# A change to a kernel

A Trainium2 kernel in raw Bass. Each change is traced through the code before it is run; then its result is given, and at the end why.

## The inputs

From the reference program:

~~~python
kernel_name = 'mk_adaln_ffn_d1_seqx_r4_7f282e'
_drawn_inputs = setup_inputs
def setup_inputs(seed: int=0):
    np.random.seed(seed)
    _w = jnp.asarray
    def _rec_inputs():
        import jax
        import jax.numpy as jnp
        _rk = jax.random.key(seed)
        x = -7.109e-05 + 0.9999 * jax.random.normal(jax.random.fold_in(_rk, 1), (32, 64, 1024), jnp.float32)
        _lenS = 64 - jax.random.randint(jax.random.fold_in(_rk, 7), (32,), 0, max(1, 64 // 4) + 1, jnp.int32)
        _lenS2 = 64 - jax.random.randint(jax.random.fold_in(_rk, 8), (32,), 0, max(1, 64 // 4) + 1, jnp.int32)
        itok_B_0_15 = jax.random.randint(jax.random.fold_in(_rk, 11), (32,), 0, 16, jnp.int32)
        return (x, itok_B_0_15)
    x, itok_B_0_15 = _rec_inputs()
    def _L0_cond_setup():
        import jax, jax.numpy as jnp
        import numpy as np
        B, C, T = (64, 64, 1024)
        S, D = (16, 64)
        key = jax.random.key(seed)
        k1, k2, k3 = jax.random.split(key, 3)
        x = jax.random.normal(k1, (B, C, T), dtype=jnp.float32)
        condition = jax.random.randint(k2, (B,), 0, S, dtype=jnp.int64)
        bound = float(np.sqrt(6.0 / C))
        weights = jax.random.uniform(k3, (S, C, D), dtype=jnp.float32, minval=-bound, maxval=bound)
        return {'x': x, 'condition': condition, 'weights': weights}
    _L0_cond_all = _L0_cond_setup()
    _L0_cond_in = {k: v for k, v in _L0_cond_all.items() if k in ('weights',)}
    del _L0_cond_all
    def _L0_ffn_setup():
        import jax, jax.numpy as jnp
        import numpy as np
        B, S, D, F = (4, 512, 1024, 4096)
        key = jax.random.key(seed)
        k = jax.random.split(key, 5)
        scale_in = 1.0 / np.sqrt(D)
        scale_out = 1.0 / np.sqrt(F)
        return {'input': jax.random.normal(k[0], (B, S, D), dtype=jnp.float32), 'inter_w': jax.random.normal(k[1], (D, F), dtype=jnp.float32) * scale_in, 'inter_b': jax.random.normal(k[2], (F,), dtype=jnp.float32) * 0.02, 'output_w': jax.random.normal(k[3], (F, D), dtype=jnp.float32) * scale_out, 'output_b': jax.random.normal(k[4], (D,), dtype=jnp.float32) * 0.02}
    _L0_ffn_all = _L0_ffn_setup()
    _L0_ffn_in = {k: v for k, v in _L0_ffn_all.items() if k in ('inter_w', 'inter_b', 'output_w', 'output_b')}
    del _L0_ffn_all
    return {'x': x, 'itok_B_0_15': itok_B_0_15, 'L0_cond_weights': _L0_cond_in['weights'], 'L0_ffn_inter_w': _L0_ffn_in['inter_w'], 'L0_ffn_inter_b': _L0_ffn_in['inter_b'], 'L0_ffn_output_w': _L0_ffn_in['output_w'], 'L0_ffn_output_b': _L0_ffn_in['output_b']}
def setup_inputs(seed=0):
    import zlib
    import numpy as np
    out = dict(_drawn_inputs(seed))
    spreads = {}
    factors = {'L0_ffn_inter_b': 5.585, 'L0_ffn_output_b': 3.976}
    for name, (base, spread) in spreads.items():
        noise = np.random.default_rng([zlib.crc32(name.encode()), seed]).standard_normal(out[name].shape)
        drawn = base * np.exp(spread * noise) if base else spread * noise
        out[name] = jnp.asarray(drawn.astype(out[name].dtype))
    for name, factor in factors.items():
        out[name] = (out[name] * factor).astype(out[name].dtype)
    return out
~~~

## The kernel

This version passes the check below. Parts that the changes do not touch are left out, as marked.

~~~python
from contextlib import ExitStack
import concourse.bass as bass
from concourse import mybir
F32 = mybir.dt.float32
F32R = mybir.dt.float32r
I32 = mybir.dt.int32
ALU = mybir.AluOpType
ACT = mybir.ActivationFunctionType
P = 128
BANK = 512
KIB = 1024
BASE = 1152
PRODUCTS = 7
FRESH = (0, 1, 5)
ROLE = (0, 1, 0, 1, 0, 1, 0)
RANK = 26
TARGETS = ((("10", 1),), (("01", 1),), (("30", -1),), (("00", 1), ("30", 1)), (("00", -1),),
           (("31", 1),), (("30", 1), ("31", 1)), (("21", -1),), (("01", -1),), (("31", -1),),
           (("20", -1), ("30", -1), ("31", -1)), (("30", -1),), (("10", 1), ("31", 1)), (), (("00", -1),), (("20", -1),),
           (("00", 1), ("01", 1), ("10", -1), ("11", -1)), (("01", -1), ("11", 1)), (("10", 1), ("11", 1)), (("21", 1),),
           (("20", 1),), (("00", -1), ("30", -1)), (("11", -1), ("21", 1)), (("11", -1), ("21", 1)), (("10", -1),),
           (("21", -1),))
FRESH2 = (0, 1, 6, 7, 8, 10, 17, 18, 19, 20, 21, 25)
P_PART = (0, 1, 15, 16, 4, None, 3, None, 5, None, 6, 7, None, None, 8, 6, 9, 10, 11, 12, None, 2, 13, 12, 14, 13)
Q_PART = (None, None, None, None, None, 0, None, 1, None, 2, 3, 4, 3, 5, None, 6, None, 3, 7, 8, 7, None, 7, None, None, 9)
P_PARTS, Q_PARTS = 17, 10
SUM_0 = (15, 16, 4)
SUM_2 = (3,)
BUFFER = (0, 1, 0, 0, 3, 0, 2, 0, 1, 2, 0, 6, 5, 2, 1, 4, 3, 0, 2, 5, 0, 3, 0, 2, 1, 0)
MIX = {2: 0, 3: 1, 6: 2, 5: 3, 7: 4, 9: 5, 10: 6, 11: 7, 13: 8, 17: 9, 14: 10, 18: 11, 20: 12, 21: 13, 22: 14, 23: 15, 24: 16, 25: 17}
B2_LATER = {"10": 12, "01": 8}
def adds(t):
    return 2 * sum(len(TARGETS[u]) for u in range(t + 1))
def build(nc, x, itok, cond_w, w1, b1, w2, b2, out):
    B, C, D = x.shape
    SETS = cond_w.shape[0]
    F = w1.shape[1]
    PER = P // C
    PASSES = 2
    TILES = B // PER // PASSES
    KB = D // P
    KH = KB // 2
    GROUP = 512
    NG = F // GROUP
    GROUPS = PASSES * NG
    CHUNKS = 2 * PRODUCTS
    S1STEPS = GROUPS * CHUNKS
    KS = NG
    RING = 3
    WARM = 11
    HRING = 5
    PAIRS = RANK * KS // 2
    TB = 4
    NPART = 10
# ... lines 55 to 60 left out
    p_mem = nc.dram_tensor("p_mem", [P_PARTS, NG // 2, P, 2, BANK], F32, kind="Internal").ap()
    q_mem = nc.dram_tensor("q_mem", [Q_PARTS, NG // 2, P, 2, BANK], F32, kind="Internal").ap()
    y_raw_mem = nc.dram_tensor("y_raw_mem", [KH, P, 4, BANK], F32, kind="Internal").ap()
    y_mem = nc.dram_tensor("y_mem", [PRODUCTS, P, 2, KH, BANK], F32, kind="Internal").ap()
    with ExitStack() as ctx:
        def at(name, kib, shape, dt=F32):
            return nc.alloc_sbuf_tensor_at(name, [P, *shape], dt, offset=BASE + int(kib * KIB))
        def sem(name):
            return ctx.enter_context(nc.semaphore(name))
        w2_buf = [at(f"w2_buf{i}", k, [KS, BANK]) for i, k in enumerate((0, 16, 32, 48, 96, 128, 200))]
        OUT = {b: at(f"out{b}", k, [TB, BANK]) for b, k in
# ... lines 72 to 80 left out
        c11, c12, c22, c21 = (at(n, 144 + 4 * i, [2, BANK]) for i, n in enumerate(("c11", "c12", "c22", "c21")))
        g11, g12, g22, g21 = (at(n, 184 + 4 * i, [2, BANK]) for i, n in enumerate(("g11", "g12", "g22", "g21")))
        x1 = [at(f"x1_{j}", k, [D]) for j, k in enumerate((128, 132, 136, 140, 156, 216, 200, 184))]
        lhs = [at(f"lhs{i}", 160 + 4 * i, [2, BANK], F32R) for i in range(RING)]
        rhs = [at(f"rhs{i}", 172 + 4 * i, [2, BANK], F32R) for i in range(RING)]
        s4_w, s1_w, s2_w = (at(n, 172 + 4 * i, [KH, 2 * P]) for i, n in enumerate(("s4_w", "s1_w", "s2_w")))
        x0 = at("x0", 172, [TILES, D])
        y1_stage = [at(f"y1_stage{i}", 188 + 4 * i, [KB, P]) for i in range(2)]
        h_raw = [at(f"h_raw{i}", k, [2, BANK]) for i, k in enumerate((112, 116, 120, 124, 216))]
        part = [at(f"part{i}", 200 + 2 * i, [BANK]) for i in range(NPART)]
        y1_in = at("y1_in", 184, [4, BANK])
        y1_out = [at(f"y1_out{i}", 192 + 4 * i, [2, BANK], F32R) for i in range(2)]
        cond_all = at("cond_all", 204, [SETS, C])[0:C]
        wdiag = at("wdiag", 208, [PASSES * TILES, P])
        b1_rows = at("b1_rows", 220, [P])
        b1_col = at("b1_col", 220.5, [F // P])
        itok_sb = at("itok_sb", 221, [B], I32)
        ones = at("ones", 96, [2 * P])
        table_ahead = at("table_ahead", 221.25, [8])
        ps = ctx.enter_context(nc.psum_tensor("ps", [P, 8, BANK], F32))
# ... lines 101 to 117 left out
        c11_kept, c12_kept, c21_kept, c22_kept = (sem(f"{n}_kept") for n in ("c11", "c12", "c21", "c22"))
        g11_kept, g22_kept = sem("g11_kept"), sem("g22_kept")
        part_kept = [sem(f"part_kept{i}") for i in range(NPART)]
        summed_0, summed_2 = sem("summed_0"), sem("summed_2")
# ... lines 122 to 136 left out
        s1_copied = sem("s1_copied")
        p5_copied = sem("p5_copied")
        s2_copied = sem("s2_copied")
        c11_gelu, c12_gelu, c21_gelu, c22_gelu = (sem(f"{n}_gelu") for n in ("c11", "c12", "c21", "c22"))
# ... lines 141 to 147 left out
        c11_added, c12_added, c22_added = (sem(f"{n}_added") for n in ("c11", "c12", "c22"))
        part_made = [sem(f"part_made{i}") for i in range(NPART)]
        part_begun = sem("part_begun")
# ... lines 151 to 155 left out
        def by_runs(columns):
            return columns.rearrange("p (b a) -> p a b", a=2)
        def runs(kept):
            return kept.rearrange("p (a b) -> p a b", a=2)
        def by_pairs(kept):
            return kept.rearrange("p (a b) -> p b a", a=2)
        def blk(b):
            return slice(b * P, (b + 1) * P)
        def step1(n, c):
            return n * CHUNKS + c
        def step2(t, q=0):
            return S1STEPS + t * KS + q
        def rhs_n(t, q=0):
            return t * KS + q
        def bank1(n, role, p):
            return 4 * (n % 2) + 2 * role + p
        def bank2(t, tb):
            return 4 * (t % 2) + tb
        def w1_part(n, c):
            i, p = divmod(c, 2)
            raw = w1_raw[n % 2]
            lo, hi = slice(p * P, (p + 1) * P), slice((2 + p) * P, (3 + p) * P)
            return (raw[:, 0:KH, lo], s1_w[:, :, lo], s2_w[:, :, lo], s4_w[:, :, lo],
                    raw[:, 0:KH, hi], raw[:, KH:KB, lo], raw[:, KH:KB, hi])[i]
        def split1(s, part):
            return lhs[s % RING][:, part, :].rearrange("p (k f) -> p k f", k=KH)
        def w2_part(t, q):
            return w2_buf[BUFFER[t]][:, q, :]
        def h_part(t, q):
            return h_raw[(t * KS + q) // 2 % HRING][:, q % 2, :]
        def summed(n):
            return P_PART[2 * n // KS] is not None and Q_PART[2 * n // KS] is not None
        def sums(n):
            return sum(summed(i) for i in range(n % HRING, n + 1, HRING))
        def blocks(n):
            return (c11, c12, c22, c21) if n < NG - 1 else (g11, g12, g22, g21)
        def kept(k, n):
            first, second = {4: (32, 16), 7: (16, 0), 8: (32, 0)}.get(k, (16, 16))
            return first * min(n, NG) + second * max(n - NG, 0)
        def wait_kept(engine, k, n):
            if n > NG and k == 8:
                engine.wait_ge(summed_0, 16 * len(SUM_0) * (n - NG))
            elif n > NG and k == 7:
                engine.wait_ge(summed_2, 16 * len(SUM_2) * (n - NG))
            elif n > 0:
                engine.wait_ge(part_kept[k], kept(k, n))
        def y1_item(n, c):
            slot = 6 * (n - 1) + c // 2 - 1
            kb, i = divmod(slot, PRODUCTS + 2)
            return kb * PRODUCTS + i - 2 if 0 < n < NG - 1 and c in range(2, CHUNKS, 2) and i >= 2 else None
        ALL_ACT, ALL_DVE = 10, 6
        BEHIND = (1, 1, 3, 3, 5, 5, 7, 9)
        def which(engine, i):
            return engine.value_load(itok_sb[0:1, i:i + 1], min_val=0, max_val=SETS - 1)
        def pick(i, number):
            j, s = divmod(i, PER)
            rows = slice(s * C, (s + 1) * C)
            return wdiag[rows, j:j + 1, rows], cond_all[:, bass.ds(number, 1), :]
        def out_of(dram, b):
            i, n = int(b[0]), int(b[1])
            return dram[i // 2, :, TB * (i % 2):TB * (i % 2 + 1), n * BANK:(n + 1) * BANK]
        ENDS = (slice(0, BANK // 2), slice(BANK // 2, BANK))
        LAST = RANK - 1
        ADDED = adds(LAST - 1)
        @block.sync
        def _(sp):
            def load_w1(n):
                i, g = n % 2, n % NG
                if n >= 2:
                    sp.wait_ge(lhs_lo, step1(n - 2, CHUNKS))
                for k in range(2):
                    cols = slice(0, GROUP)
                    if n == 0 and k == 0:
                        sp.dma_start(w1_raw[0][:, 0:KH, 0:2 * P], w1_v[:, 0:KH, 0:2 * P]).then_inc(a11_in, 16)
                        cols = slice(2 * P, GROUP)
                    sp.dma_start(w1_raw[i][:, k * KH:(k + 1) * KH, cols],
                                 w1_v[:, k * KH:(k + 1) * KH, g * GROUP + cols.start:g * GROUP + cols.stop]).then_inc(w1_in[i][k], 16)
            def keep(mem, i, n, tile, done):
                g = n % NG
                sp.dma_start(mem[i, g // 2, :, g % 2, :], tile).then_inc(done, 16)
            def keep_part(mem, i, n, k):
                sp.wait_ge(part_made[k], n + 1)
                keep(mem, i, n, part[k][:], part_kept[k])
            def keep_first(n, c):
                h11, h12, h22, h21 = blocks(n)
                if c == 0:
                    sp.wait_ge(c12_gelu, 2 * n + 2)
                    keep(p_mem, 13, n, h12[:, 1, :], c12_kept)
                    sp.wait_ge(c22_gelu, 2 * n + 2)
                    keep(p_mem, 14, n, h22[:, 1, :], c22_kept)
                if c == 1:
                    keep_part(p_mem, 0, n, 0)
                if c == 2:
                    sp.wait_ge(c11_gelu, 2 * n + 2)
                    keep(p_mem, 9, n, h11[:, 0, :], c11_kept)
                    keep(p_mem, 1, n, h11[:, 1, :], c11_kept)
                    keep_part(p_mem, 3, n, 8)
                    keep_part(p_mem, 16, n, 8)
                if c == 3:
                    keep_part(p_mem, 11, n, 2)
                    keep_part(p_mem, 8, n, 3)
                    sp.wait_ge(c21_gelu, 2 * n + 1)
                    keep(p_mem, 7, n, h21[:, 0, :], c21_kept)
                    keep_part(p_mem, 6, n, 9)
                if c == 4:
                    keep_part(p_mem, 12, n, 5)
                    keep_part(p_mem, 10, n, 1)
                    keep_part(p_mem, 2, n, 4)
                    keep_part(p_mem, 15, n, 4)
                if c == 5:
                    keep_part(p_mem, 4, n, 6)
                    keep_part(p_mem, 5, n, 7)
            def keep_second(n, c):
                if c == 0:
                    sp.wait_ge(c22_gelu, 2 * n + 2)
                    keep(q_mem, 0, n, g22[:, 1, :], g22_kept)
                    keep_part(q_mem, 4, n, 9)
                if c == 1:
                    keep_part(q_mem, 3, n, 0)
                if c == 2:
                    sp.wait_ge(c11_gelu, 2 * n + 2)
                    keep(q_mem, 9, n, g11[:, 1, :], g11_kept)
                if c == 3:
                    keep_part(q_mem, 5, n, 1)
                if c == 4:
                    keep_part(q_mem, 1, n, 2)
                    keep_part(q_mem, 7, n, 3)
                if c == 5:
                    keep_part(q_mem, 2, n, 5)
                    keep_part(q_mem, 8, n, 6)
                    keep_part(q_mem, 6, n, 4)
            def keep_y1(item):
                kb, i = divmod(item, PRODUCTS)
                sp.wait_ge(y1_split, item + 1)
                sp.dma_start(y_mem[i][:, :, kb, :], y1_out[item % 2][:].bitcast(F32)).then_inc(y1_kept[item % 2], 16)
                if i == PRODUCTS - 1 and kb + 1 < KH:
                    sp.dma_start(y1_in[:], y_raw_mem[kb + 1]).then_inc(y1_back, 16)
            def load_y(i):
                if i == 0:
                    for k in range(2):
                        sp.wait_ge(y1_kept[k], 16 * KH * PRODUCTS // 2)
                sp.wait_ge(step_done, step1(NG - 1, 2 * i + 2))
                sp.dma_start(y[i][:].bitcast(F32), y_mem[i]).then_inc(y_in[i], 16)
            def load_h(n):
                t, u = divmod(n, KS // 2)
                if n >= HRING:
                    sp.wait_ge(lhs_lo, step2(0, 2 * (n - HRING) + 2))
                mem, i = (p_mem, P_PART[t]) if P_PART[t] is not None else (q_mem, Q_PART[t])
                sp.dma_start(h_raw[n % HRING][:], mem[i, u]).then_inc(h_in[n % HRING], 16)
            def load_w2(z, b):
                r, n = int(b[0]), int(b[1])
                sp.dma_start(w2_buf[z][:], w2_v[r][:, :, n * BANK:(n + 1) * BANK]).then_inc(w2_in[z], 16)
            def load_x(b):
                sp.dma_start(OUT[b][:], out_of(x_tok, b)).then_inc(x_in[b], 16)
            def store(b):
                sp.dma_start(out_of(out_tok, b), OUT[b][:]).then_inc(out_done, 16)
            sp.dma_start(cond_all[:, 0:SETS // 2], cond_sets[:, 0:SETS // 2]).then_inc(cond_in, 16)
            for j in range(2):
                sp.dma_start(x0[:, j, 0:BANK], x_tok[0, :, j, 0:BANK]).then_inc(x0_half[j], 16)
                sp.dma_start(x0[:, j, BANK:D], x_tok[0, :, j, BANK:D]).then_inc(x0_in[j], 16)
            for j in range(2, TILES):
                sp.dma_start(x0[:, j, :], x_tok[0, :, j, :]).then_inc(x0_in[j], 16)
# ... lines 318 to 330 left out
            for n in range(GROUPS):
                for c in range(CHUNKS):
# ... lines 333 to 343 left out
                        keep_y1(y1_item(n, c))
                    if n == NG - 1 and c in range(4, CHUNKS, 2):
                        load_y(c // 2 - 2)
                    if n == NG and c in (0, 2):
                        load_y(5 + c // 2)
                    if n == GROUPS - 1:
                        if c == 2:
                            sp.wait_ge(lhs_lo, step1(n - 1, CHUNKS))
                            wait_kept(sp, 0, NG)
                            for i in range(HRING - 1):
                                load_h(i)
                        if c in (4, 6, 8):
                            sp.wait_ge(step_done, step1(n, c - 2))
                            load_w2(c // 2 - 2, ("20", "11", "10")[c // 2 - 2])
                        if c == 12:
                            sp.wait_ge(step_done, step1(n, c - 2))
                            load_x("10")
            for n in range(HRING - 1, PAIRS):
                if n == 4:
                    for c in range(4):
                        keep_second(GROUPS - 1, c)
                    sp.wait_ge(step_done, step1(GROUPS - 1, 8))
                    load_w2(3, "30")
                    sp.wait_ge(c11_kept, 32 * NG)
                    wait_kept(sp, 8, GROUPS)
                    wait_kept(sp, 9, GROUPS)
                if n == 5:
                    keep_second(GROUPS - 1, 4)
                if n == 6:
                    keep_second(GROUPS - 1, 5)
                if n == 7:
                    load_x("01")
                if n == 8:
                    for k in (1, 2, 3, 4, 5, 6, 7):
                        wait_kept(sp, k, NG)
                    for done in (c12_kept, c21_kept, c22_kept):
                        sp.wait_ge(done, 16 * NG)
                if n == 9:
                    sp.wait_ge(step_done, step1(GROUPS - 1, 12))
                    load_x("30")
                if n == 11:
                    load_x("00")
                if n == 13:
# ... lines 387 to 389 left out
                if n == 16:
                    sp.wait_ge(c11_gelu, 2 * GROUPS)
                    sp.wait_ge(c12_gelu, 2 * GROUPS)
                    sp.wait_ge(c22_gelu, 2 * GROUPS)
                    load_x("31")
                if n == 18:
                    sp.wait_ge(step_done, step1(GROUPS - 1, CHUNKS))
                    load_w2(4, "01")
                if n == 20:
                    for k in range(NPART):
                        wait_kept(sp, k, GROUPS)
                    sp.wait_ge(g11_kept, 16 * NG)
                    sp.wait_ge(g22_kept, 16 * NG)
                if n == 21:
                    sp.wait_ge(lhs_lo, step1(GROUPS - 1, CHUNKS))
                    load_w2(5, "21")
                if n == 26:
# ... lines 407 to 453 left out
        def _(pool):
            nc.gpsimd.memset(wdiag[0:C, :, C:P], 0.0).then_inc(wdiag_zero, 1)
            nc.gpsimd.memset(wdiag[C:P, :, 0:C], 0.0).then_inc(wdiag_zero, 1)
            pool.wait_ge(itok_in, 16)
            number = which(pool, 0)
            pool.wait_ge(cond_in, 32)
            for i in range(0, TILES * PER, 3):
                to, of = pick(i, which(pool, i) if i > 0 else number)
                nc.gpsimd.tensor_copy(to, of).then_inc(picked[0], 1)
            pool.wait_ge(picked[0], 6)
            def picks1(first_j, end_j):
                for i in range((TILES + first_j) * PER, (TILES + end_j) * PER):
                    to, of = pick(i, which(pool, i))
                    nc.gpsimd.tensor_copy(to, of).then_inc(picked1, 1)
                pool.wait_ge(picked1, end_j * PER)
            def sum_part(i, n, k, done):
                g = n % NG
                pool.dma_start(p_mem[i, g // 2, :, g % 2, :], part[k][:], accum_op=ALU.add).then_inc(done, 16)
            def sum_0(n):
                if n == NG:
                    for k in (4, 6, 8):
                        wait_kept(pool, k, NG)
                pool.wait_ge(part_made[8], n + 1)
                for i in SUM_0:
                    sum_part(i, n, 8, summed_0)
            def sum_2(n):
                pool.wait_ge(part_made[7], n + 1)
                for i in SUM_2:
                    sum_part(i, n, 7, summed_2)
            picks1(0, TILES)
            for n in range(GROUPS):
# ... lines 485 to 489 left out
                if n == 0:
                    pool.wait_ge(a11_in, 16)
                for k in range(2):
                    pool.wait_ge(w1_in[n % 2][k], 16 * (n // 2 + 1))
                if n == 1:
                    pool.wait_ge(y_split, 2 * PRODUCTS)
                if n > 0:
                    pool.wait_ge(lhs_lo, step1(n - 1, 4))
                else:
                    pool.wait_ge(cond_done, KB)
                    pool.wait_ge(lhs_lo, 2)
                nc.gpsimd.tensor_tensor(s1_w[:], a21, a22, ALU.add).then_inc(s_made[0], 1)
                pool.wait_ge(lhs_lo, step1(n - 1, 6) if n > 0 else 4)
                pool.wait_ge(s_made[0], n + 1)
                nc.gpsimd.tensor_tensor(s2_w[:], s1_w[:], a11, ALU.subtract).then_inc(s_made[1], 1)
                pool.wait_ge(lhs_lo, step1(n - 1, 8) if n > 0 else 6)
                pool.wait_ge(s_made[1], n + 1)
                nc.gpsimd.tensor_tensor(s4_w[:], a12, s2_w[:], ALU.subtract).then_inc(s_made[3], 1)
                nc.gpsimd.tensor_tensor(a21, a11, a21, ALU.subtract).then_inc(s_made[2], 1)
# ... lines 509 to 513 left out
            def add_b2(b):
                cols = slice(int(b[1]) * BANK, (int(b[1]) + 1) * BANK)
                if b in B2_LATER:
                    pool.wait_ge(acc_added, adds({"10": 0, "01": 1}[b]))
                else:
                    pool.wait_ge(x_in[b], 16)
                for tb in range(TB):
                    pool.dma_start(OUT[b][:, tb, :], b2[cols].partition_broadcast(P), accum_op=ALU.add).then_inc(b2_in[b], 16)
            def add_second(n):
                t, u = divmod(n, KS // 2)
                pool.wait_ge(h_in[n % HRING], 16 * (n // HRING + 1))
                pool.dma_start(h_raw[n % HRING][:], q_mem[Q_PART[t], u], accum_op=ALU.add).then_inc(h_sum[n % HRING], 16)
            for b in ("30", "10", "00", "01", "31", "21", "20"):
                add_b2(b)
            for k in range(NPART):
                wait_kept(pool, k, GROUPS)
            pool.wait_ge(g11_kept, 16 * NG)
            for n in range(PAIRS):
                if n == 60:
                    add_b2("11")
                if summed(n):
                    add_second(n)
        @block.tensor
        def _(pe):
            def cond(n):
                for j in range(n * TB, (n + 1) * TB):
                    pe.wait_ge(x0_half[j] if j < 2 else x0_in[j], 16)
                    for e in range(3):
                        pe.wait_ge(picked[e], len(range(e, PER * (j + 1), 3)))
                    for kb in range(KB):
                        if j < 2 and kb == KH:
                            pe.wait_ge(x0_in[j], 16)
                        if j == TB:
                            pe.wait_ge(kept_dve if kb % 2 else kept_act, kb // 2 + 1)
                        last = nc.tensor.matmul(ps[:, kb, blk(j - n * TB)], x0[:, j, blk(kb)], wdiag[:, j, :],
                                                start=True, stop=True)
# ... lines 550 to 564 left out
            def first(n, c):
# ... lines 566 to 570 left out
                elif i == 0 and n == 0:
                    pe.wait_ge(kept_dve if p else kept_act, KH + 1)
                elif i == 0:
                    pe.wait_ge(y1_taken, 2 * TILES)
                if i == 1 and n == 0:
                    pe.wait_ge(kept_dve if p else kept_act, KH + 2)
                if i == 1 and n >= 2:
                    pe.wait_ge(c11_added, 2 * (n - 2) + p + 1)
                if i == 2:
                    pe.wait_ge(s1_copied, 2 * n + p + 1)
                if i == 3:
                    pe.wait_ge(p5_copied, 2 * n + p + 1)
                if i == 4:
                    pe.wait_ge(s2_copied, 2 * n + p + 1)
                if i == 5:
                    pe.wait_ge(c12_added, 2 * n + p + 1)
                if i == 6:
                    pe.wait_ge(c22_added, 2 * n + p + 1)
# ... lines 589 to 600 left out
            def second(t, q):
# ... lines 602 to 604 left out
                for tb in range(TB):
                    if q == 0 and t >= 2 and tb % 2 == 0:
                        pe.wait_ge(acc_added, adds(t - 3) + (tb // 2 + 1) * len(TARGETS[t - 2]))
                    if q == 0 and t < 2 and tb == 0:
                        pe.wait_ge(c21_gelu, 2 * (GROUPS - 1 + t))
                        pe.wait_ge(c11_added, 2 * (GROUPS - 1 + t))
                    for u, (a, w) in enumerate(((0, 0), (0, 1), (1, 0))):
                        last = nc.tensor.matmul(ps[:, bank2(t, tb), :], lhs[s % RING][:, a, blk(tb)], by_pairs(rhs[r][:, w, :]),
# ... lines 613 to 650 left out
        def _(act):
            def y_keep(n):
                for kb in ((0, 2, 4, 6), (0, 2, 4, 5, 6, 7))[n]:
                    act.wait_ge(cond_done, n * KB + kb + 1)
                    to = ((b11, b12), (b21, b22))[kb // KH][n]
                    nc.scalar.activation(runs(to[:, kb % KH, :]), by_runs(ps[:, kb, :]), ACT.Copy).then_inc(kept_act, 1)
            def y1_take(j):
                for k in range(2):
                    act.wait_ge(cond1_done, 2 * j + k + 1)
                    if j >= 2 and k == 0:
                        act.wait_ge(y1_staged[j % 2], 32 * (j // 2))
                    nc.scalar.activation(y1_stage[j % 2][:, k * KH:(k + 1) * KH, :].rearrange("p k t -> p (k t)"),
                                         ps[:, 4 + 2 * (j % 2) + k, :], ACT.Copy).then_inc(y1_taken, 1)
            def y_high(i):
                for u in range(2):
                    if i in (0, 3, 5):
                        act.wait_ge(kept_act, {0: u + 1, 3: ALL_ACT, 5: ALL_ACT}[i])
                        act.wait_ge(kept_dve, {0: u + 1, 3: ALL_DVE, 5: ALL_DVE}[i])
                    else:
                        act.wait_ge(y_t, 2 * (0, 1, 2, 0, 3, 0, 4)[i] + u - 1)
                    whole = (b11, t1_y, t2_y, b22, t3_y, b21, t4_y)[i]
                    half = slice(2 * u, 2 * u + 2)
                    nc.scalar.activation(y[i][:, 0, half, :], whole[:, half, :], ACT.Copy).then_inc(y_hi, 1)
            def high1(n, c):
                i, p = divmod(c, 2)
                s = step1(n, c)
                if s >= RING:
                    act.wait_ge(step_done, s - RING + 1)
                if i == 0 and n == 0:
                    act.wait_ge(a11_in, 16)
                elif i in (0, 5, 6):
                    act.wait_ge(w1_in[n % 2][i != 0], 16 * (n // 2 + 1))
                else:
                    act.wait_ge(s_made[(None, 0, 1, 3, 2)[i]], n + 1)
                nc.scalar.activation(split1(s, 0), w1_part(n, c), ACT.Copy).then_inc(lhs_hi, 1)
            def copy1(n, c, p, to, copied):
                act.wait_ge(step_done, step1(n, c) + 1)
                nc.scalar.activation(to[:, p, :], ps[:, bank1(n, ROLE[c // 2], p), :], ACT.Copy).then_inc(copied, 1)
            def gelu(n, m, p, to, of, made):
                col = 4 * (n % NG) + 2 * m + p
                nc.scalar.activation(to[:, p, :], of, ACT.Gelu_apprx_tanh, bias=b1_col[:, col:col + 1]).then_inc(made, 1)
            def gelu_c11(n, p):
                act.wait_ge(c11_added, 2 * n + p + 1)
                if n >= NG:
                    act.wait_ge(part_made[7], n)
                    act.wait_ge(c11_kept, 32 * NG)
                if n > NG:
                    act.wait_ge(g11_kept, 16 * (n - NG))
                gelu(n, 0, p, blocks(n)[0], c11[:, p, :], c11_gelu)
            def gelu_c21(n, p):
                act.wait_ge(step_done, step1(n, 12 + p) + 1)
                if 0 < n and p == 0:
                    act.wait_ge(part_made[7], n)
                    act.wait_ge(c21_kept, 16 * min(n, NG))
                gelu(n, 1, p, blocks(n)[3], ps[:, bank1(n, 0, p), :], c21_gelu)
            def negate(n, k, of, of_made):
                act.wait_ge(of_made, 2 * n + 2 if k == 8 or n >= NG else 2 * n + 1)
                wait_kept(act, k, n)
                nc.scalar.activation(part[k][:], of, ACT.Copy, scale=-1.0).then_inc(part_made[k], 1)
            def trail(n, c):
                if c == 0:
                    gelu_c11(n, 0)
                    if n >= NG:
                        negate(n, 9, g22[:, 0, :], c22_gelu)
                if c == 1:
                    gelu_c11(n, 1)
                    gelu_c21(n, 0)
                    if n < NG:
                        negate(n, 8, blocks(n)[0][:, 1, :], c11_gelu)
                if c == 2:
                    gelu_c21(n, 1)
                    if n < NG:
                        negate(n, 9, blocks(n)[3][:, 0, :], c21_gelu)
            def within(n, c):
                if (n, c) == (0, 10):
                    act.wait_ge(b1_ready, P // 32)
                if c in (4, 5):
                    p = c - 4
                    if 0 < n < NG and p == 0:
                        act.wait_ge(c11_kept, 32 * n)
                        act.wait_ge(part_made[2], n)
                        act.wait_ge(part_made[3], n)
                    copy1(n, p, p, c11, s1_copied)
                if c in (6, 7):
                    p = c - 6
                    if 0 < n < NG and p == 0:
                        act.wait_ge(c22_kept, 16 * n)
                        act.wait_ge(part_made[5], n)
                    copy1(n, 2 + p, p, c22, p5_copied)
                if c in (8, 9):
                    if 0 < n < NG and c == 8:
                        act.wait_ge(c12_kept, 16 * n)
                    copy1(n, c - 4, c - 8, c12, s2_copied)
                if c in (10, 11):
                    p = c - 10
                    act.wait_ge(c12_added, 2 * n + p + 1)
                    if (n, c) == (NG - 1, 10):
                        for k in range(2):
                            act.wait_ge(y1_kept[k], 16 * KH * PRODUCTS // 2)
                    if n >= NG:
                        act.wait_ge(part_made[7], n)
                        act.wait_ge(c12_kept, 16 * NG)
                    gelu(n, 0, p, blocks(n)[1], c12[:, p, :], c12_gelu)
                if c in (12, 13):
                    p = c - 12
                    act.wait_ge(c22_added, 2 * n + p + 1)
                    if n >= NG:
                        act.wait_ge(part_made[7], n)
                        act.wait_ge(c22_kept, 16 * NG)
                    if n > NG:
                        act.wait_ge(g22_kept, 16 * (n - NG))
                    gelu(n, 1, p, blocks(n)[2], c22[:, p, :], c22_gelu)
            def high2(t, q):
                s, r, n = step2(t, q), rhs_n(t, q) % RING, rhs_n(t, q) // 2
                act.wait_ge(step_done, s - RING + 1)
                act.wait_ge(h_in[n % HRING], 16 * (n // HRING + 1))
                if summed(n):
                    act.wait_ge(h_sum[n % HRING], 16 * sums(n))
                nc.scalar.activation(lhs[s % RING][:, 0, :], h_part(t, q), ACT.Copy).then_inc(lhs_hi, 1)
                if t in MIX:
                    act.wait_ge(mixed, 4 * MIX[t] + q // 2 + 1)
                elif q == 0:
                    act.wait_ge(w2_in[BUFFER[t]], {0: 16, 1: 16, 4: 16, 8: 32, 12: 16, 15: 32, 16: 32, 19: 16}[t])
                nc.scalar.activation(runs(rhs[r][:, 0, :]), by_runs(w2_part(t, q)), ACT.Copy).then_inc(rhs_hi, 1)
            def y1_high(kb, i):
                item = kb * PRODUCTS + i
                if i == 0:
                    act.wait_ge(y1_back, 16 * (kb + 1))
                if i in (1, 2, 4, 6):
                    act.wait_ge(y1_t, 4 * kb + {1: 1, 2: 2, 4: 3, 6: 4}[i])
                if item >= 2:
                    act.wait_ge(y1_kept[item % 2], 16 * (item // 2))
                nc.scalar.activation(runs(y1_out[item % 2][:, 0, :]), by_runs(y1_in[:, (0, 0, 0, 3, 1, 2, 2)[i], :]), ACT.Copy).then_inc(y1_hi, 1)
            act.dma_start(cond_all[:, SETS // 2:SETS], cond_sets[:, SETS // 2:SETS]).then_inc(cond_in, 16)
            act.dma_start(itok_sb[0:1], itok.rearrange("(o b) -> o b", o=1)).then_inc(itok_in, 16)
# ... lines 786 to 791 left out
            for i in range(1, TILES * PER, 3):
                to, of = pick(i, which(act, i) if i > 1 else number)
                nc.scalar.activation(to, of, ACT.Copy).then_inc(picked[1], 1)
            y_keep(0)
            y_high(0)
# ... lines 797 to 826 left out
        def _(dve):
            def y_keep(n):
                for kb in ((1, 3, 5, 7), (1, 3))[n]:
                    dve.wait_ge(cond_done, n * KB + kb + 1)
                    to = ((b11, b12), (b21, b22))[kb // KH][n]
                    nc.vector.tensor_copy(runs(to[:, kb % KH, :]), by_runs(ps[:, kb, :])).then_inc(kept_dve, 1)
            def y_low(i):
                whole = (b11, t1_y, t2_y, b22, t3_y, b21, t4_y)[i]
                for u in range(2):
                    dve.wait_ge(y_hi, 2 * i + u + 1)
                    half = slice(2 * u, 2 * u + 2)
                    nc.vector.tensor_tensor(y[i][:, 1, half, :], whole[:, half, :], y[i][:, 0, half, :].bitcast(F32),
                                            ALU.subtract).then_inc(y_split, 1)
            def t1_sum(u):
                dve.wait_ge(kept_act, KH + 1 + u)
                dve.wait_ge(kept_dve, KH + 1 + u)
                half = slice(2 * u, 2 * u + 2)
                nc.vector.tensor_tensor(t1_y[:, half], b12[:, half], b11[:, half], ALU.subtract).then_inc(y_t, 1)
            def y_sum(to, a, b):
                for u in range(2):
                    half = slice(2 * u, 2 * u + 2)
                    nc.vector.tensor_tensor(to[:, half], a[:, half], b[:, half], ALU.subtract).then_inc(y_t, 1)
            def low1(n, c):
                s = step1(n, c)
                dve.wait_ge(lhs_hi, s + 1)
                nc.vector.tensor_tensor(split1(s, 1), w1_part(n, c), split1(s, 0).bitcast(F32),
                                        ALU.subtract).then_inc(lhs_lo, 1)
            def add1(n, c, p, tile, added):
                dve.wait_ge(step_done, step1(n, c) + 1)
                bank = bank1(n, ROLE[c // 2], p)
                nc.vector.tensor_tensor(tile[:, p, :], ps[:, bank, :], tile[:, p, :], ALU.add).then_inc(added, 1)
            def add_c11(n, p):
                dve.wait_ge(s1_copied, 2 * n + p + 1)
                add1(n, 10 + p, p, c11, c11_added)
            def begin(k, n, a, b, op):
                wait_kept(dve, k, n)
                nc.vector.tensor_tensor(part[k][:], a, b, op).then_inc(part_begun, 1)
            def combine(k, n, a, b, op):
                wait_kept(dve, k, n)
                nc.vector.tensor_tensor(part[k][:], a, b, op).then_inc(part_made[k], 1)
            def trail_first(n, c):
                q11, q12, q22, q21 = blocks(n)
                h00, h01, h02, h03 = q11[:, 0, :], q11[:, 1, :], q21[:, 0, :], q21[:, 1, :]
                h10, h11, h12, h13 = q12[:, 0, :], q12[:, 1, :], q22[:, 0, :], q22[:, 1, :]
                if c == 0:
                    add_c11(n, 1)
                    dve.wait_ge(c12_gelu, 2 * n + 2)
                    dve.wait_ge(c22_gelu, 2 * n + 2)
                    combine(0, n, h12, h11, ALU.subtract)
                    begin(1, n, h10, h13, ALU.subtract)
                if c == 1:
                    begin(2, n, h10, h11, ALU.add)
                if c == 2:
                    dve.wait_ge(c11_gelu, 2 * n + 1)
                    dve.wait_ge(part_begun, 2 * n + 2)
                    combine(2, n, part[2][:], h00, ALU.add)
                    combine(3, n, part[1][:], h00, ALU.add)
                if c == 3:
                    dve.wait_ge(c21_gelu, 2 * n + 1)
                    combine(5, n, h02, h12, ALU.add)
                    dve.wait_ge(part_made[3], n + 1)
                    combine(1, n, part[1][:], h02, ALU.subtract)
                    dve.wait_ge(part_made[0], n + 1)
                    dve.wait_ge(part_made[9], n + 1)
                    combine(4, n, part[9][:], part[0][:], ALU.subtract)
                if c == 4:
                    dve.wait_ge(c21_gelu, 2 * n + 2)
                    dve.wait_ge(part_made[8], n + 1)
                    combine(6, n, part[8][:], h03, ALU.subtract)
                    combine(7, n, part[3][:], h03, ALU.subtract)
            def trail_second(n, c):
                h20, h21, h22, h23 = g11[:, 0, :], g11[:, 1, :], g21[:, 0, :], g21[:, 1, :]
                h30, h31, h32, h33 = g12[:, 0, :], g12[:, 1, :], g22[:, 0, :], g22[:, 1, :]
                if c == 0:
                    add_c11(n, 1)
                    dve.wait_ge(c12_gelu, 2 * n + 2)
                    dve.wait_ge(c22_gelu, 2 * n + 2)
                    combine(8, n, h31, h33, ALU.add)
                    combine(0, n, h30, h32, ALU.add)
                if c == 2:
                    dve.wait_ge(c11_gelu, 2 * n + 2)
                    combine(1, n, h20, h30, ALU.subtract)
                if c == 3:
                    dve.wait_ge(c21_gelu, 2 * n + 2)
                    combine(2, n, h23, h20, ALU.subtract)
                    combine(3, n, h21, h23, ALU.add)
                    dve.wait_ge(part_made[3], n + 1)
                    begin(4, n, part[3][:], h22, ALU.subtract)
                if c == 4:
                    dve.wait_ge(part_made[2], n + 1)
                    combine(5, n, part[2][:], h30, ALU.add)
                    combine(6, n, h22, part[2][:], ALU.subtract)
                    dve.wait_ge(part_begun, 2 * NG + n - NG + 1)
                    combine(4, n, part[4][:], h32, ALU.add)
                if c == 5:
                    dve.wait_ge(part_made[5], n + 1)
                    combine(7, n, part[5][:], h31, ALU.add)
            def within(n, c):
                if c in (9, 10):
                    p = c - 9
                    dve.wait_ge(s2_copied, 2 * n + p + 1)
                    add1(n, 6 + p, p, c12, c12_added)
                if c in (11, 12):
                    p = c - 11
                    dve.wait_ge(p5_copied, 2 * n + p + 1)
                    add1(n, 8 + p, p, c22, c22_added)
                if c == 13:
                    add_c11(n, 0)
            def low2(t, q):
                s, r = step2(t, q), rhs_n(t, q) % RING
                dve.wait_ge(lhs_hi, s + 1)
                nc.vector.tensor_tensor(lhs[s % RING][:, 1, :], h_part(t, q), lhs[s % RING][:, 0, :].bitcast(F32),
                                        ALU.subtract).then_inc(lhs_lo, 1)
                dve.wait_ge(rhs_hi, rhs_n(t, q) + 1)
                nc.vector.tensor_tensor(runs(rhs[r][:, 1, :]), by_runs(w2_part(t, q)), runs(rhs[r][:, 0, :]).bitcast(F32),
                                        ALU.subtract).then_inc(rhs_lo, 1)
            def add2(t, i):
# ... lines 944 to 952 left out
                if sign > 0:
                    nc.vector.tensor_tensor(to, of, to, ALU.add).then_inc(acc_added, 1)
                else:
                    nc.vector.tensor_tensor(to, to, of, ALU.subtract).then_inc(acc_added, 1)
            def mix(t, u, to, a, b, op):
                pair = slice(2 * u, 2 * u + 2)
                dve.wait_ge(mixed, 4 * MIX[t] + u)
                nc.vector.tensor_tensor(w2_buf[to][:, pair], w2_buf[a][:, pair], w2_buf[b][:, pair], op).then_inc(mixed, 1)
            def mix_w2(w, u):
                if w == 0:
# ... lines 963 to 1006 left out
            def beside(w, i):
                if w > 0 and i < 2 * len(TARGETS[w - 1]):
                    add2(w - 1, i)
                if (w, i) in ((11, 6), (11, 7), (12, 2), (12, 3)):
                    mix(13, (w - 11) * 2 + i % 2, 2, 2, 0, ALU.add)
                if i >= 4:
                    mix_w2(w, i - 4)
            def y1_sum(kb, n):
                to, a, b = ((0, 1, 0), (0, 3, 0), (1, 3, 1), (2, 2, 0))[n]
                if n == 0:
                    dve.wait_ge(y1_back, 16 * (kb + 1))
                if n in (1, 3):
                    dve.wait_ge(y1_t, 4 * kb + (1 if n == 1 else 3))
                if n in (0, 1, 3):
                    dve.wait_ge(y1_split, kb * PRODUCTS + (1, 2, 0, 6)[n])
                nc.vector.tensor_tensor(y1_in[:, to, :], y1_in[:, a, :], y1_in[:, b, :], ALU.subtract).then_inc(y1_t, 1)
            def y1_low(kb, i):
                item = kb * PRODUCTS + i
                dve.wait_ge(y1_hi, item + 1)
                o = y1_out[item % 2]
                nc.vector.tensor_tensor(runs(o[:, 1, :]), by_runs(y1_in[:, (0, 0, 0, 3, 1, 2, 2)[i], :]), runs(o[:, 0, :]).bitcast(F32),
                                        ALU.subtract).then_inc(y1_split, 1)
# ... lines 1029 to 1095 left out
_INS = ["x", "itok_B_0_15", "L0_cond_weights", "L0_ffn_inter_w", "L0_ffn_inter_b", "L0_ffn_output_w", "L0_ffn_output_b"]
def kernel(**inputs):
# ... lines 1098 to 1103 left out
    for name in _INS:
        a = _np.ascontiguousarray(inputs[name])
        arrays[f"in_{name}_dram"] = a
        args.append(nc.dram_tensor(f"in_{name}_dram", a.shape, _mybir.dt.from_np(a.dtype), kind="ExternalInput").ap())
    out = nc.dram_tensor("out_dram", arrays["in_x_dram"].shape, F32, kind="ExternalOutput").ap()
# ... lines 1109 to 1112 left out
~~~

## The check

Each version is built for the chip and then run in the instruction-level simulator with its race detector on. The run must end, and the outputs must be finite and agree with the reference within bounds. A version can fail by a data race, a semaphore race, a deadlock, NaN or inf, wrong values, a read of memory that it has not written, or a refusal by the build. The simulator fills memory that was never written with NaN and refuses most reads of bytes that still belong to an earlier tile.

## Change 1, to the kernel above

~~~diff
--- before.py
+++ after.py
@@ -187,8 +187,10 @@
             return P_PART[2 * n // KS] is not None and Q_PART[2 * n // KS] is not None
         def sums(n):
             return sum(summed(i) for i in range(n % HRING, n + 1, HRING))
+        def sum_tiles(n):
+            return (c11, c12) if n % 2 == 0 else (c12, c11)
         def blocks(n):
-            return (c11, c12, c22, c21) if n < NG - 1 else (g11, g12, g22, g21)
+            return (*sum_tiles(n), c22, c21) if n < NG - 1 else (g11, g12, g22, g21)
         def kept(k, n):
             first, second = {4: (32, 16), 7: (16, 0), 8: (32, 0)}.get(k, (16, 16))
             return first * min(n, NG) + second * max(n - NG, 0)
@@ -350,7 +352,8 @@
                         if c == 2:
                             sp.wait_ge(lhs_lo, step1(n - 1, CHUNKS))
                             wait_kept(sp, 0, NG)
-                            for i in range(HRING - 1):
+                            sp.wait_ge(c11_kept, 32 * NG)
+                            for i in range(HRING):
                                 load_h(i)
                         if c in (4, 6, 8):
                             sp.wait_ge(step_done, step1(n, c - 2))
@@ -358,22 +361,20 @@
                         if c == 12:
                             sp.wait_ge(step_done, step1(n, c - 2))
                             load_x("10")
-            for n in range(HRING - 1, PAIRS):
-                if n == 4:
+            for n in range(HRING, PAIRS):
+                if n == 5:
                     for c in range(4):
                         keep_second(GROUPS - 1, c)
                     sp.wait_ge(step_done, step1(GROUPS - 1, 8))
                     load_w2(3, "30")
-                    sp.wait_ge(c11_kept, 32 * NG)
-                    wait_kept(sp, 8, GROUPS)
-                    wait_kept(sp, 9, GROUPS)
-                if n == 5:
+                if n == 6:
                     keep_second(GROUPS - 1, 4)
-                if n == 6:
                     keep_second(GROUPS - 1, 5)
                 if n == 7:
                     load_x("01")
                 if n == 8:
+                    wait_kept(sp, 8, GROUPS)
+                    wait_kept(sp, 9, GROUPS)
                     for k in (1, 2, 3, 4, 5, 6, 7):
                         wait_kept(sp, k, NG)
                     for done in (c12_kept, c21_kept, c22_kept):
@@ -523,7 +524,7 @@
                 t, u = divmod(n, KS // 2)
                 pool.wait_ge(h_in[n % HRING], 16 * (n // HRING + 1))
                 pool.dma_start(h_raw[n % HRING][:], q_mem[Q_PART[t], u], accum_op=ALU.add).then_inc(h_sum[n % HRING], 16)
-            for b in ("30", "10", "00", "01", "31", "21", "20"):
+            for b in ("30", "00", "31", "01", "21", "20", "10"):
                 add_b2(b)
             for k in range(NPART):
                 wait_kept(pool, k, GROUPS)
@@ -696,7 +697,7 @@
                     act.wait_ge(c11_kept, 32 * NG)
                 if n > NG:
                     act.wait_ge(g11_kept, 16 * (n - NG))
-                gelu(n, 0, p, blocks(n)[0], c11[:, p, :], c11_gelu)
+                gelu(n, 0, p, blocks(n)[0], sum_tiles(n)[0][:, p, :], c11_gelu)
             def gelu_c21(n, p):
                 act.wait_ge(step_done, step1(n, 12 + p) + 1)
                 if 0 < n and p == 0:
@@ -727,10 +728,10 @@
                 if c in (4, 5):
                     p = c - 4
                     if 0 < n < NG and p == 0:
-                        act.wait_ge(c11_kept, 32 * n)
-                        act.wait_ge(part_made[2], n)
-                        act.wait_ge(part_made[3], n)
-                    copy1(n, p, p, c11, s1_copied)
+                        act.wait_ge(c12_kept, 16 * n)
+                        act.wait_ge(part_made[0], n)
+                        act.wait_ge(part_begun, 2 * n)
+                    copy1(n, p, p, sum_tiles(n)[0], s1_copied)
                 if c in (6, 7):
                     p = c - 6
                     if 0 < n < NG and p == 0:
@@ -739,8 +740,10 @@
                     copy1(n, 2 + p, p, c22, p5_copied)
                 if c in (8, 9):
                     if 0 < n < NG and c == 8:
-                        act.wait_ge(c12_kept, 16 * n)
-                    copy1(n, c - 4, c - 8, c12, s2_copied)
+                        act.wait_ge(c11_kept, 32 * n)
+                        act.wait_ge(part_made[2], n)
+                        act.wait_ge(part_made[3], n)
+                    copy1(n, c - 4, c - 8, sum_tiles(n)[1], s2_copied)
                 if c in (10, 11):
                     p = c - 10
                     act.wait_ge(c12_added, 2 * n + p + 1)
@@ -750,7 +753,7 @@
                     if n >= NG:
                         act.wait_ge(part_made[7], n)
                         act.wait_ge(c12_kept, 16 * NG)
-                    gelu(n, 0, p, blocks(n)[1], c12[:, p, :], c12_gelu)
+                    gelu(n, 0, p, blocks(n)[1], sum_tiles(n)[1][:, p, :], c12_gelu)
                 if c in (12, 13):
                     p = c - 12
                     act.wait_ge(c22_added, 2 * n + p + 1)
@@ -857,7 +860,7 @@
                 nc.vector.tensor_tensor(tile[:, p, :], ps[:, bank, :], tile[:, p, :], ALU.add).then_inc(added, 1)
             def add_c11(n, p):
                 dve.wait_ge(s1_copied, 2 * n + p + 1)
-                add1(n, 10 + p, p, c11, c11_added)
+                add1(n, 10 + p, p, sum_tiles(n)[0], c11_added)
             def begin(k, n, a, b, op):
                 wait_kept(dve, k, n)
                 nc.vector.tensor_tensor(part[k][:], a, b, op).then_inc(part_begun, 1)
@@ -925,7 +928,7 @@
                 if c in (9, 10):
                     p = c - 9
                     dve.wait_ge(s2_copied, 2 * n + p + 1)
-                    add1(n, 6 + p, p, c12, c12_added)
+                    add1(n, 6 + p, p, sum_tiles(n)[1], c12_added)
                 if c in (11, 12):
                     p = c - 11
                     dve.wait_ge(p5_copied, 2 * n + p + 1)
~~~

### Trace

1. The diff in order.
 - `sum_tiles(n)`: (c11, c12) for even n, swapped for odd n; `blocks(n)` uses it for n < NG-1.
 - SP at n = GROUPS-1, c = 2: adds `c11_kept >= 32*NG` and issues `load_h(0..4)` instead of 0..3.
 - SP pair loop starts at 5. The n == 4 block moves to n == 5 without the waits on part_kept 8/9, which move to n == 8. Both later `keep_second` calls sit at n == 6.
 - Pool: order of `add_b2` changes, "10" last.
 - ACT: `gelu_c11`, the copies at c = 4, 5, 8, 9 and the gelu at c = 10, 11 use `sum_tiles`; the waits at c = 4 and c = 8 are exchanged.
 - DVE: `add_c11` and the c = 9, 10 adds use `sum_tiles`.

2. Numbers: F = 4096 gives NG = 8 and KS = 8, GROUPS = 16, CHUNKS = 14, HRING = 5, PAIRS = 104.

3. Group 0 holds its h11 in c11 and its h12 in c12. Group 1, c = 4 copies S1 into `sum_tiles(1)[0]` = c12. Who still reads group 0's h12 tile? SP's `keep(p_mem, 13, ...)` is closed by `c12_kept >= 16`. On DVE, `combine(0)` reads its h11, `begin(1)` its h10, and `begin(2)` both. The waits `part_made[0] >= 1` and `part_begun >= 2` cover those, since there are two begins per group. This copy is ordered.

4. Group 1, c = 8 copies into c11, which held group 0's h11 tile. Its readers are two keeps (`c11_kept >= 32`), `combine(2)` and `combine(3)` with h00 (`part_made[2]`, `part_made[3]` >= 1), and ACT's own `negate(0, 8)`, issued in trail c = 1. That read comes before ACT's `high1(1, 4)`, whose `lhs_hi` increment reaches ACT again through `lhs_lo` and the copy's wait on `step_done`, and DVE's `combine(6)` needs `part_made[8]`. For ordering beyond that, SP's keep of part 8 gives no trouble because it reads `part[8]`, not c11. No cross-engine reader remains.

5. Could the earlier waits for group 1 deadlock? `begin(2)` is in DVE's trail at c = 1, behind the waits `c12_gelu >= 2` and `c22_gelu >= 2`, made by ACT in group 0 at c = 10..13. The copy at c = 4 comes later than all of them. At c = 8, `combine(2)` needs `c11_gelu >= 1`, made at trail c = 0. No cycle shows.

6. Middle and end of the swap. Group 6 is in (c11, c12), group 7 in (c12, c11), with gelus going to g11 and g12. Group 7's c = 4 waits for the readers of group 6's c12, and c = 8 for those of c11. Group 8 writes c11 at c = 4 with no kept wait. Its last reader is ACT's gelu of group 7 at c = 10, 11, before ACT's `high1(8, 0)`, whose `lhs_hi` increment reaches the copy through `lhs_lo` and its wait on `step_done`; no DMA reads c11 after group 6. Group 8's c12 was last read by `gelu_c11(7, p)` at trail c = 0, 1. From group 8 on, no kept data is in c11 or c12. The DVE adds name the same tile as the copies through the same function, so `s1_copied` and `s2_copied` still guard them.

7. Now the SP prefetch. `load_h(4)`: t = 1, u = 0, P_PART[1] = 1, so the source is p_mem[1, 0]. That is kept by `keep(p_mem, 1, n, h11[:, 1, :], c11_kept)`, two increments per group. The added `c11_kept >= 256` closes the DRAM side.

8. Destination of `load_h(4)`: h_raw[4] starts at offset 216 KiB. The tile is [2, BANK] F32 = 4096 bytes, so it covers 216..220. What else lives there? `part[i]` starts at 200 + 2*i and takes 2048 bytes, so part[8] is 216..218 and part[9] is 218..220. Of the parts, h_raw[4] covers exactly these two; x1[5] is at 216..220 too. The other four, at 112..128, touch no part.

9. Are parts 8 and 9 finished when SP reaches n = 15, c = 2? `trail_second` for group 15 does `combine(8, n, h31, h33, ALU.add)` after `c12_gelu >= 32` and `c22_gelu >= 32`. The second needs ACT's c = 12, 13 of group 15. ACT's trail does `negate(n, 9, g22[:, 0, :], c22_gelu)` with the same `c22_gelu >= 32`. Both writes come well after chunk 2. The old code put `wait_kept(sp, 8, GROUPS)` and `wait_kept(sp, 9, GROUPS)` before `load_h(4)`; the new code has them at n == 8.

10. Does another wait order them? SP's waits in the prefetch block before the load are `lhs_lo >= step1(14, 14)`, `part_kept[0]` for NG groups and `c11_kept >= 256`. None concerns group 15's parts. In the other direction, `combine(8, 15)` waits `summed_0 >= 16*3*7 = 336`, and `negate(15, 9)` waits `part_kept[9] >= 16*8 + 16*7 = 240`. Neither is incremented by `load_h(4)`, which increments h_in[4]. ACT waits on h_in[4] first in `high2` with n = 4, stage-two work whose product needs the last stage-one steps. So nothing printed orders the load behind either part write.

11. The reads conflict too. `sum_0(14)` DMAs part[8] to p_mem three times after `part_made[8] >= 15`, and SP has no wait for `summed_0` before the load. Even if the load landed early, part[8] and part[9] of group 15 would overwrite pair 4's h data before `high2(1, 0)` reads it. Wrong values would follow on a chip, but the unordered overlap is met earlier.

12. Remaining places. At n == 5 and n == 6, `load_h(5)` needs `lhs_lo >= step2(0, 2)` and `load_h(6)` needs step2(0, 4); both are inputs already loaded by then. The reordered `add_b2` has "10" waiting `acc_added >= 2`, reached after round 0. Its consumers in add2 and store are in omitted lines, so this stays undecided. It acts after group 15.

13. Weighing: the tile swap is covered by its exchanged waits. The early `load_h(4)` writes bytes 216..220 KiB while part[8] and part[9] are still to be written and read for the last group, and no wait orders it behind those accesses or behind `sum_0(14)`'s reads of part[8]. The forecast is a data race in SBUF between SP's DMA and the part tiles, with wrong values on a chip only as its consequence.

Verdict before the run: it fails with a data race (chance of passing: 3 in 100).

### Result

The version failed with a data race.

~~~text
RaceCondition: Single-core race (core 0)
WRITE(h_raw4_110) without proper synchronization with prior op READ(part8_119) that updates summed_0 to 336, but this WRITE only waited on summed_0 >= 288. Both are SDMA packets (numbered per (queue, engine) ring, over the whole run, in the order their producers registered them): prior is packets on SWDGE queue 0 (qPoolDynamic) engines 0,1,2,3,4,5,6,7,8,9,10,11,12,13,14,15 (#26 on engine 0); current is packets on HWDGE queue of SP (qSPDynamicHW) engines 0,1,2,3,4,5,6,7,8,9,10,11,12,13,14,15 (#311 on engine 0): different DMA queues, and nothing but a waited semaphore orders packets across queue [cut]
Prior Instruction I-1601 :  PL DMACopy out=[dt.float32@p_mem_set+2490368:[[1024, 128], [1, 512]]] in=[dt.float32@part8_119_set:[[512, 128], [1, 512]]] queue=qPoolDynamic mode=Copy oob_is_err=True cce_op=AluOpType.add single_packet=False ant_dge_precooked=False  update:S[summed_0]+=16
Current Instruction I-702 :  SP DMACopy out=[dt.float32@h_raw4_110_set:[[1024, 128], [1, 1024]]] in=[dt.float32@p_mem_set+524288:[[1024, 128], [1, 1024]]] queue=qSPDynamicHW mode=Copy oob_is_err=True cce_op=AluOpType.bypass single_packet=False ant_dge_precooked=True  update:S[h_in4]+=16
~~~

## Trying a fix

Step 11 names this pair: the READ is `sum_0(14)` on `part[8]`, raising `summed_0` to 336; the WRITE is `load_h(4)` into h_raw[4], covered only to 288. The load must follow 384 on `summed_0` and group 15's keep of `part[9]`, as step 9 shows.

~~~diff
--- before.py
+++ after.py
@@ -354,5 +354,5 @@
                             wait_kept(sp, 0, NG)
                             sp.wait_ge(c11_kept, 32 * NG)
-                            for i in range(HRING):
+                            for i in range(HRING - 1):
                                 load_h(i)
                         if c in (4, 6, 8):
@@ -362,10 +362,12 @@
                             sp.wait_ge(step_done, step1(n, c - 2))
                             load_x("10")
-            for n in range(HRING, PAIRS):
-                if n == 5:
+            for n in range(HRING - 1, PAIRS):
+                if n == 4:
                     for c in range(4):
                         keep_second(GROUPS - 1, c)
                     sp.wait_ge(step_done, step1(GROUPS - 1, 8))
                     load_w2(3, "30")
+                    wait_kept(sp, 8, GROUPS)
+                    wait_kept(sp, 9, GROUPS)
                 if n == 6:
                     keep_second(GROUPS - 1, 4)
@@ -374,6 +376,4 @@
                     load_x("01")
                 if n == 8:
-                    wait_kept(sp, 8, GROUPS)
-                    wait_kept(sp, 9, GROUPS)
                     for k in (1, 2, 3, 4, 5, 6, 7):
                         wait_kept(sp, k, NG)
~~~

`load_h(4)` now follows `summed_0` >= 384 and `part_kept[9]` >= 256, and `keep_second(15, 0)` is issued before that wait, so it can be met. The tile swap, the early `c11_kept` wait, the joined keeps at n == 6 and the new `add_b2` order stay. The remaining risk is a second fault in the swap or in `add_b2`, whose partners in left-out lines, such as the offsets of the OUT tiles, were laid out for the old order. Chance of passing: 83 in 100.

The patched version passed the check.

The pass confirms that `load_h(4)` is ordered behind the last uses of `part[8]` and `part[9]`, though the patched version was not run on a chip. The patch cures the fault and gives up the chunk 2 prefetch of pair 4. The early `c11_kept` wait stays. Pairs 0 to 3 read only `p_mem[0]` and do not need it; pair 4 reads `p_mem[1]`, and this wait covers that read. The forecast's risk about OUT offsets rested on left-out lines; no second fault showed.

## Why change 1 failed

Only a waited semaphore orders packets across DMA queues: the message says so, and the Trainium skill's DMA page agrees. Before the change, `wait_kept(sp, 8, GROUPS)` and `wait_kept(sp, 9, GROUPS)` stood ahead of `load_h(4)`. A chip could be harmed too: group 15's part writes can also land on pair 4's h data before it is used (inferred, not run).

The trace in hindsight. The trace reached the cause before the run.

Step 1 is false in "the waits at c = 4 and c = 8 are exchanged", repeated in step 13 as "exchanged waits". Chunk 4 also gains `part_made[0]` >= n and `part_begun` >= 2 * n, which stood at neither place; step 3 uses them correctly. Step 1 is also false in "the waits on part_kept 8/9": `wait_kept(sp, 8, GROUPS)` waits on `summed_0` for 384, and only the call for 9 waits on `part_kept`.

The patched version keeps the tile swap, so its passing supports steps 3 to 6. It also keeps the `add_b2` order that step 12 left undecided over omitted lines.

To carry over. When a prefetch into an aliased tile is issued earlier, list every tile sharing its bytes and check that the load is still ordered, directly or through other waits, after their last writers and readers, whether these are engine instructions or DMAs, including accumulating DMAs on another queue.
